# Start-up split over more engines, first steady-state trip of the delta pipeline unrolled, and re-based `l_xT` counts in the linear recurrence

A Trainium2 kernel in raw Bass, reviewed for correctness before it was run.

## The reference

~~~python
import numpy as np
import jax
import jax.numpy as jnp
def _softmax(x, axis=-1):
    return jax.nn.softmax(x, axis=axis)
def _gelu(x):
    return jax.nn.gelu(x, approximate=True)
def _silu(x):
    return jax.nn.silu(x)
def _sigmoid(x):
    return jax.nn.sigmoid(x)
def _layernorm(x, axis=-1, eps=1e-05):
    m = jnp.mean(x, axis=axis, keepdims=True)
    v = jnp.var(x, axis=axis, keepdims=True)
    return (x - m) / jnp.sqrt(v + eps)
def _scatter_add(tgt, idx, src, axis=0):
    return tgt.at[idx].add(src)
def _segment_sum(src, seg, n):
    return jax.ops.segment_sum(src, seg, n)
kernel_name = 'mk_hybrid_d1_jaxref_r8_0636eb'
def setup_inputs(seed: int=0):
    np.random.seed(seed)
    _w = jnp.asarray
    def _L0_attn_a_setup():
        import jax, jax.numpy as jnp
        import numpy as np
        from jax.scipy.linalg import solve_triangular
        H = 4
        CHUNK = 64
        NORM_EPS = 1e-05
        def _l2norm(x):
            return x / jnp.clip(jnp.linalg.norm(x, axis=-1, keepdims=True), 1e-12)
        def _deltanet_forward(hidden_states, conv_w, Wq, Wk, Wv, Wb, Wg, norm_w, Wo):
            B, L, D = hidden_states.shape
            Kc = conv_w.shape[1]
            dqh = Wq.shape[1] // H
            dvh = Wv.shape[1] // H
            xp = jnp.pad(hidden_states, ((0, 0), (Kc - 1, 0), (0, 0)))
            h = sum((conv_w[:, i] * xp[:, i:i + L, :] for i in range(Kc)))
            h = jax.nn.silu(h)
            q = (h @ Wq).reshape(B, L, H, dqh).transpose(0, 2, 1, 3)
            k = (h @ Wk).reshape(B, L, H, dqh).transpose(0, 2, 1, 3)
            v = (h @ Wv).reshape(B, L, H, dvh).transpose(0, 2, 1, 3)
            q = _l2norm(q)
            k = _l2norm(k)
            beta = jax.nn.sigmoid(h @ Wb).transpose(0, 2, 1)
            qm = q.reshape(B * H, L, dqh)
            km = k.reshape(B * H, L, dqh)
            vm = v.reshape(B * H, L, dvh)
            bm = beta.reshape(B * H, L)
            Nc = L // CHUNK
            eye = jnp.eye(CHUNK, dtype=q.dtype)
            def per_head(qh, kh, vh, bh):
                qs = qh.reshape(Nc, CHUNK, dqh)
                ks_ = kh.reshape(Nc, CHUNK, dqh)
                vs = vh.reshape(Nc, CHUNK, dvh)
                bs = bh.reshape(Nc, CHUNK)
                def step(S, xs):
                    qc, kc, vc, bc = xs
                    kb = kc * bc[:, None]
                    A = jnp.tril(kb @ kc.T, -1)
                    U = solve_triangular(eye + A, vc * bc[:, None] - kb @ S, lower=True)
                    o = qc @ S + jnp.tril(qc @ kc.T) @ U
                    return (S + kc.T @ U, o)
                S0 = jnp.zeros((dqh, dvh), qh.dtype)
                _, o = jax.lax.scan(step, S0, (qs, ks_, vs, bs))
                return o.reshape(L, dvh)
            o = jax.vmap(per_head)(qm, km, vm, bm)
            o = o.reshape(B, H, L, dvh).transpose(0, 2, 1, 3)
            g = (h @ Wg).reshape(B, L, H, dvh)
            rms = o * jax.lax.rsqrt(jnp.mean(o * o, axis=-1, keepdims=True) + NORM_EPS)
            out = rms * norm_w * (g * jax.nn.sigmoid(g))
            return out.reshape(B, L, H * dvh) @ Wo
        key = jax.random.key(seed)
        ks = jax.random.split(key, 9)
        B, L, D = (4, 512, 128)
        dk, dv = (64, 128)
        s = 0.02
        return {'hidden_states': jax.random.normal(ks[0], (B, L, D), jnp.float32), 'conv_w': jax.random.normal(ks[1], (D, 4), jnp.float32) * 0.2, 'Wq': jax.random.normal(ks[2], (D, dk), jnp.float32) * s, 'Wk': jax.random.normal(ks[3], (D, dk), jnp.float32) * s, 'Wv': jax.random.normal(ks[4], (D, dv), jnp.float32) * s, 'Wb': jax.random.normal(ks[5], (D, H), jnp.float32) * s, 'Wg': jax.random.normal(ks[6], (D, dv), jnp.float32) * s, 'norm_w': jnp.ones((dv // H,), jnp.float32), 'Wo': jax.random.normal(ks[7], (dv, D), jnp.float32) * s}
    _L0_attn_a_in = _L0_attn_a_setup()
    def _L0_attn_b_setup():
        import jax, jax.numpy as jnp
        import numpy as np
        B, L, H, U = (4, 512, 128, 128)
        key = jax.random.key(seed)
        k0, k1, k2, k3 = jax.random.split(key, 4)
        inputs = jax.random.normal(k0, (B, L, H), dtype=jnp.float32)
        W_rkv = jax.random.normal(k1, (H, 3 * U), dtype=jnp.float32) / np.sqrt(H)
        b_rkv = jnp.zeros((3 * U,), dtype=jnp.float32)
        W_o = jax.random.normal(k2, (U, H), dtype=jnp.float32) / np.sqrt(U)
        b_o = jnp.zeros((H,), dtype=jnp.float32)
        r_min, r_max = (0.9, 0.999)
        u = jax.random.uniform(k3, (U,), dtype=jnp.float32)
        nu_log = jnp.log(-0.5 * jnp.log(u * (r_max ** 2 - r_min ** 2) + r_min ** 2))
        gamma_log = jnp.zeros((U,), dtype=jnp.float32)
        return {'inputs': inputs, 'W_rkv': W_rkv, 'b_rkv': b_rkv, 'W_o': W_o, 'b_o': b_o, 'nu_log': nu_log, 'gamma_log': gamma_log}
    _L0_attn_b_in = _L0_attn_b_setup()
    def _L0_ffn_setup():
        import math
        import jax, jax.numpy as jnp
        import numpy as np
        TOP_K = 2
        _GELU_C = math.sqrt(2.0 / math.pi)
        def gelu_new(x):
            return 0.5 * x * (1.0 + jnp.tanh(_GELU_C * (x + 0.044715 * x * x * x)))
        key = jax.random.key(seed)
        ks = jax.random.split(key, 6)
        B, T, C, E, H = (2, 256, 128, 8, 512)
        s_in = 1.0 / math.sqrt(C)
        s_hid = 1.0 / math.sqrt(H)
        return {'x': jax.random.normal(ks[0], (B, T, C), dtype=jnp.float32), 'router_w': jax.random.normal(ks[1], (E, C), dtype=jnp.float32) * s_in, 'w_fc': jax.random.normal(ks[2], (E, C, H), dtype=jnp.float32) * s_in, 'b_fc': jax.random.normal(ks[3], (E, H), dtype=jnp.float32) * 0.02, 'w_proj': jax.random.normal(ks[4], (E, H, C), dtype=jnp.float32) * s_hid, 'b_proj': jax.random.normal(ks[5], (E, C), dtype=jnp.float32) * 0.02}
    _L0_ffn_in = _L0_ffn_setup()
    _d = {'L0_attn_a_hidden_states': _L0_attn_a_in['hidden_states'], 'L0_attn_a_conv_w': _L0_attn_a_in['conv_w'], 'L0_attn_a_Wq': _L0_attn_a_in['Wq'], 'L0_attn_a_Wk': _L0_attn_a_in['Wk'], 'L0_attn_a_Wv': _L0_attn_a_in['Wv'], 'L0_attn_a_Wb': _L0_attn_a_in['Wb'], 'L0_attn_a_Wg': _L0_attn_a_in['Wg'], 'L0_attn_a_norm_w': _L0_attn_a_in['norm_w'], 'L0_attn_a_Wo': _L0_attn_a_in['Wo'], 'L0_attn_b_W_rkv': _L0_attn_b_in['W_rkv'], 'L0_attn_b_b_rkv': _L0_attn_b_in['b_rkv'], 'L0_attn_b_W_o': _L0_attn_b_in['W_o'], 'L0_attn_b_b_o': _L0_attn_b_in['b_o'], 'L0_attn_b_nu_log': _L0_attn_b_in['nu_log'], 'L0_attn_b_gamma_log': _L0_attn_b_in['gamma_log'], 'L0_ffn_router_w': _L0_ffn_in['router_w'], 'L0_ffn_w_fc': _L0_ffn_in['w_fc'], 'L0_ffn_b_fc': _L0_ffn_in['b_fc'], 'L0_ffn_w_proj': _L0_ffn_in['w_proj'], 'L0_ffn_b_proj': _L0_ffn_in['b_proj']}
    _x0 = _d['L0_attn_a_hidden_states']
    _d['L0_attn_a_hidden_states'] = jax.random.normal(jax.random.fold_in(jax.random.key(seed), 1), (8, 1024, 128), dtype=_x0.dtype)
    del _x0
    return _d
def reference(L0_attn_a_hidden_states, L0_attn_a_conv_w, L0_attn_a_Wq, L0_attn_a_Wk, L0_attn_a_Wv, L0_attn_a_Wb, L0_attn_a_Wg, L0_attn_a_norm_w, L0_attn_a_Wo, L0_attn_b_W_rkv, L0_attn_b_b_rkv, L0_attn_b_W_o, L0_attn_b_b_o, L0_attn_b_nu_log, L0_attn_b_gamma_log, L0_ffn_router_w, L0_ffn_w_fc, L0_ffn_b_fc, L0_ffn_w_proj, L0_ffn_b_proj):
    def _L0_attn_a_ref(hidden_states, conv_w, Wq, Wk, Wv, Wb, Wg, norm_w, Wo):
        import jax, jax.numpy as jnp
        import numpy as np
        from jax.scipy.linalg import solve_triangular
        H = 4
        CHUNK = 64
        NORM_EPS = 1e-05
        def _l2norm(x):
            return x / jnp.clip(jnp.linalg.norm(x, axis=-1, keepdims=True), 1e-12)
        def _deltanet_forward(hidden_states, conv_w, Wq, Wk, Wv, Wb, Wg, norm_w, Wo):
            B, L, D = hidden_states.shape
            Kc = conv_w.shape[1]
            dqh = Wq.shape[1] // H
            dvh = Wv.shape[1] // H
            xp = jnp.pad(hidden_states, ((0, 0), (Kc - 1, 0), (0, 0)))
            h = sum((conv_w[:, i] * xp[:, i:i + L, :] for i in range(Kc)))
            h = jax.nn.silu(h)
            q = (h @ Wq).reshape(B, L, H, dqh).transpose(0, 2, 1, 3)
            k = (h @ Wk).reshape(B, L, H, dqh).transpose(0, 2, 1, 3)
            v = (h @ Wv).reshape(B, L, H, dvh).transpose(0, 2, 1, 3)
            q = _l2norm(q)
            k = _l2norm(k)
            beta = jax.nn.sigmoid(h @ Wb).transpose(0, 2, 1)
            qm = q.reshape(B * H, L, dqh)
            km = k.reshape(B * H, L, dqh)
            vm = v.reshape(B * H, L, dvh)
            bm = beta.reshape(B * H, L)
            Nc = L // CHUNK
            eye = jnp.eye(CHUNK, dtype=q.dtype)
            def per_head(qh, kh, vh, bh):
                qs = qh.reshape(Nc, CHUNK, dqh)
                ks_ = kh.reshape(Nc, CHUNK, dqh)
                vs = vh.reshape(Nc, CHUNK, dvh)
                bs = bh.reshape(Nc, CHUNK)
                def step(S, xs):
                    qc, kc, vc, bc = xs
                    kb = kc * bc[:, None]
                    A = jnp.tril(kb @ kc.T, -1)
                    U = solve_triangular(eye + A, vc * bc[:, None] - kb @ S, lower=True)
                    o = qc @ S + jnp.tril(qc @ kc.T) @ U
                    return (S + kc.T @ U, o)
                S0 = jnp.zeros((dqh, dvh), qh.dtype)
                _, o = jax.lax.scan(step, S0, (qs, ks_, vs, bs))
                return o.reshape(L, dvh)
            o = jax.vmap(per_head)(qm, km, vm, bm)
            o = o.reshape(B, H, L, dvh).transpose(0, 2, 1, 3)
            g = (h @ Wg).reshape(B, L, H, dvh)
            rms = o * jax.lax.rsqrt(jnp.mean(o * o, axis=-1, keepdims=True) + NORM_EPS)
            out = rms * norm_w * (g * jax.nn.sigmoid(g))
            return out.reshape(B, L, H * dvh) @ Wo
        return _deltanet_forward(hidden_states, conv_w, Wq, Wk, Wv, Wb, Wg, norm_w, Wo)
    def _L0_attn_b_ref(inputs, W_rkv, b_rkv, W_o, b_o, nu_log, gamma_log):
        import jax, jax.numpy as jnp
        import numpy as np
        B, L, H, U = (4, 512, 128, 128)
        rkv = jnp.einsum('blh,hu->blu', inputs, W_rkv) + b_rkv
        r, k, v = jnp.split(rkv, 3, axis=-1)
        r = jax.nn.sigmoid(r)
        k = jnp.exp(k)
        kv = k * v
        u = jnp.concatenate([kv, k], axis=-1)
        nu = jnp.exp(jnp.concatenate([nu_log, nu_log]))
        gamma = jnp.exp(nu_log + gamma_log) - 1.0
        lam = jnp.exp(-nu)
        a = jnp.broadcast_to(lam, u.shape)
        def combine(c1, c2):
            a1, x1 = c1
            a2, x2 = c2
            return (a1 * a2, x1 * a2 + x2)
        _, y = jax.lax.associative_scan(combine, (a, u), axis=1)
        u1, u2 = jnp.split(y, 2, axis=-1)
        x = (u1 + gamma * kv) / (u2 + gamma * k + 1e-06) * r
        return jnp.einsum('blu,uh->blh', x, W_o) + b_o
    def _L0_ffn_ref(x, router_w, w_fc, b_fc, w_proj, b_proj):
        import math
        import jax, jax.numpy as jnp
        import numpy as np
        TOP_K = 2
        _GELU_C = math.sqrt(2.0 / math.pi)
        def gelu_new(x):
            return 0.5 * x * (1.0 + jnp.tanh(_GELU_C * (x + 0.044715 * x * x * x)))
        B, T, C = x.shape
        E = router_w.shape[0]
        N = B * T
        xf = x.reshape(N, C)
        logits = xf @ router_w.T
        probs = jax.nn.softmax(logits, axis=-1)
        topk_probs, topk_idx = jax.lax.top_k(probs, TOP_K)
        topk_probs = topk_probs / jnp.sum(topk_probs, axis=-1, keepdims=True)
        combine = jnp.zeros((N, E), dtype=x.dtype).at[jnp.arange(N)[:, None], topk_idx].add(topk_probs)
        h = gelu_new(jnp.einsum('nc,ech->neh', xf, w_fc) + b_fc)
        out = jnp.einsum('neh,ehc->nec', h, w_proj) + b_proj
        y = jnp.einsum('nec,ne->nc', out, combine)
        return y.reshape(B, T, C)
    x = L0_attn_a_hidden_states
    x = x + _L0_attn_a_ref(_layernorm(x, axis=-1), L0_attn_a_conv_w, L0_attn_a_Wq, L0_attn_a_Wk, L0_attn_a_Wv, L0_attn_a_Wb, L0_attn_a_Wg, L0_attn_a_norm_w, L0_attn_a_Wo)
    x = x + _L0_ffn_ref(_layernorm(x, axis=-1), L0_ffn_router_w, L0_ffn_w_fc, L0_ffn_b_fc, L0_ffn_w_proj, L0_ffn_b_proj)
    x = x + _L0_attn_b_ref(_layernorm(x, axis=-1), L0_attn_b_W_rkv, L0_attn_b_b_rkv, L0_attn_b_W_o, L0_attn_b_b_o, L0_attn_b_nu_log, L0_attn_b_gamma_log)
    x = x + _L0_ffn_ref(_layernorm(x, axis=-1), L0_ffn_router_w, L0_ffn_w_fc, L0_ffn_b_fc, L0_ffn_w_proj, L0_ffn_b_proj)
    return x
_drawn_inputs = setup_inputs
def setup_inputs(seed=0):
    import zlib
    import numpy as np
    out = dict(_drawn_inputs(seed))
    spreads = {'L0_attn_a_norm_w': (1.0, 0.6),
     'L0_attn_b_b_rkv': (0.0, 0.1),
     'L0_attn_b_b_o': (0.0, 0.1),
     'L0_attn_b_gamma_log': (0.0, 2.0)}
    factors = {'L0_attn_a_Wb': 27.591}
    for name, (base, spread) in spreads.items():
        noise = np.random.default_rng([zlib.crc32(name.encode()), seed]).standard_normal(out[name].shape)
        drawn = base * np.exp(spread * noise) if base else spread * noise
        out[name] = jnp.asarray(drawn.astype(out[name].dtype))
    for name, factor in factors.items():
        out[name] = (out[name] * factor).astype(out[name].dtype)
    return out
~~~

## The kernel before

This version passed the check below.

Parts that the change does not touch are left out, as marked.

~~~python
from contextlib import ExitStack
import concourse.bass as bass
from concourse import mybir
F32 = mybir.dt.float32
F32R = mybir.dt.float32r
U32 = mybir.dt.uint32
ALU = mybir.AluOpType
ACT = mybir.ActivationFunctionType
AXX = mybir.AxisListType.X
P = 128
D = 128
HEADS = 4
DK = 16
DKP = 32
DV = 32
RH = DV + DK
C = 32
Q = P // C
SUB = 16
LN_EPS = 1e-5
RMS_EPS = 1e-5
NORM_MIN_SQ = 1e-24
E_CONST = 2.718281828459045
def bc(ap, axis, n):
    v = ap.unsqueeze(axis)
    shape = list(v.shape)
    shape[axis] = n
    return v.to_broadcast(shape)
class Chain:
# ... lines 30 to 38 left out
    def wait(self, k=None):
        self.eng.wait_ge(self.sem, self.base + (self.k if k is None else k))
    def enter(self, i, per):
        self.done, self.per, self.k = self.base + self.k, per, 0
        self.base = i * per + self.done
    def leave(self, n):
        assert self.k == self.per, f"{self.k} links in the body, {self.per} stated"
        self.base, self.k = self.done + n * self.per, 0
def hybrid_kernel(nc, ap, out, phases=4):
    B, L, _ = ap["hidden"].shape
    NB = B * L // P
    BPB = L // P
    E, _, HID = ap["w_fc"].shape
    HC = HID // P
    GB = 4
    GT = GB * P
    NG = NB // GB
    GPB = BPB // GB
    assert GPB == 2
    NPROJ = 2 * HEADS * DK + 2 * HEADS * DV + HEADS
    KW = HEADS * DK
    KQ, V0, G0, B0 = 2 * HEADS * DK, 2 * HEADS * DK, 2 * HEADS * DK + HEADS * DV, NPROJ - HEADS
    ctx = ExitStack()
    with ctx:
        delta_ctx = ExitStack()
        def sb(name, shape, dt=F32):
            return ctx.enter_context(nc.sbuf_tensor(name, [P] + shape, dt))
        def sb1(name, shape, dt=F32):
            return delta_ctx.enter_context(nc.sbuf_tensor(name, [P] + shape, dt))
        def sem(name):
            return ctx.enter_context(nc.semaphore(name))
        ps = ctx.enter_context(nc.psum_tensor("ps", [P, 8, 512], F32))
# ... lines 71 to 112 left out
        R = sb1("R", [BPB, HEADS, RH])
# ... lines 114 to 135 left out
        NS = 8
        A = sb1("A", [NS, KW])
        S = sb1("S", [NS, HEADS * DV])
# ... lines 139 to 184 left out
        SEMS = {}
# ... lines 186 to 190 left out
        out_v = out.rearrange("b (n p) c -> p (b n) c", p=P)
        x_v = ap["hidden"].rearrange("b (n p) c -> b p n c", p=P)
        NCH = BPB * Q
        NPAIR = BPB // 2
        L_VAR, L_RSTD, L_Y, L_T, L_CONV = 1, 2, 4, 9, 32
        A_PROJ, A_NORM, A_KN, A_R, A_KQT, A_GRAM = 0, 8, 20, 22, 26, 33
        B_COPY, B_PBD, B_INV, B_TC, B_TBD, B_CKN = 16, 20, 1, 32, 33, 31
        B_APPLY, C_APPLY = ((0, 35), (1, 38)), ((2, 9), (3, 12))
        C_NORMW, C_POST = (5, 24), (17, 33)
        SLOTS = C_POST[-1] + 9
        BK_O, BK_P, BK_B, BK_A = 4, 5, 6, 7
        def spread(act, ring, src, count):
            for q in range(Q):
                r = slice(C * q, C * q + C)
                ins = act.copy(ring[r, :, :, r], src[r])
            ins.then_inc(count, 1)
        N_W = 18
        @block.sync
        def _(sp):
            sp.dma_start(x[:, 0:BPB, :], x_v[0]).then_inc(s("x_in"), 16)
            kw = HEADS * DK
            vw = HEADS * DV
            loads = [
                (conv_w[:, :], ap["conv_w"]),
                (w_all[:, 0:kw], ap["Wk"]), (w_all[:, kw:2 * kw], ap["Wq"]),
                (w_all[:, V0:V0 + vw], ap["Wv"]), (w_all[:, G0:G0 + vw], ap["Wg"]),
                (w_all[:, B0:NPROJ], ap["Wb"]), (wo[:, :], ap["Wo"]),
                (normw[:, :], ap["norm_w"].partition_broadcast(P)),
                (w_rkv[:, :], ap["W_rkv"]), (b_rkv[:, :], ap["b_rkv"].rearrange("(t p) -> p t", p=P)),
                (w_o[:, :], ap["W_o"]), (bo_row[0:1, :], ap["b_o"].rearrange("(a n) -> a n", a=1)),
                (nu_col[:, :], ap["nu_log"].rearrange("(p a) -> p a", a=1)),
                (ga_col[:, :], ap["gamma_log"].rearrange("(p a) -> p a", a=1)),
                (router[0:E, :], ap["router_w"]),
                (bfc_rows[0:E * HC, :], ap["b_fc"].rearrange("e (c p) -> (e c) p", p=P)),
                (b_pr2[0:E, :], ap["b_proj"]), (b_pr2[E:2 * E, :], ap["b_proj"]),
            ]
            assert len(loads) == N_W
            with nc.allow_non_contiguous_dma(reason="a few hundred 4-byte elements, once"):
                for dst, src in loads:
                    sp.dma_start(dst, src).then_inc(s("w_in"), 16)
            sp.wait_ge(s("x_in"), 16)
            for b in range(1, B):
                sp.dma_start(x[:, b * BPB:(b + 1) * BPB, :], x_v[b]).then_inc(s("x_in"), 16)
                sp.wait_ge(s("x_in"), 16 * (b + 1))
            if phases >= 2:
                sp.wait_ge(s("phase_done"), 1)
                for e in range(E):
                    sp.dma_start(w_fc[:, e, :], ap["w_fc"][e]).then_inc(s("fc_in"), 16)
                    sp.dma_start(w_pr[:, e * HC:(e + 1) * HC, :], ap["w_proj"][e].rearrange("(c p) n -> p c n", p=P))\
                        .then_inc(s("pr_in"), 16)
                    sp.wait_ge(s("fc_in"), 16 * e + 16)
                    sp.wait_ge(s("pr_in"), 16 * e + 16)
            if phases >= 4:
                with sp.Fori(0, NG) as g:
                    sp.wait_ge(s("moe1_x"), g + 1)
                    sp.dma_start(out_v[:, bass.ds(g * GB, GB), :], x[:, bass.ds(g * GB, GB), :]).then_inc(s("stored"), 16)
            else:
                sp.wait_ge(s("phase_done"), phases)
                with sp.Fori(0, NG) as g:
                    sp.dma_start(out_v[:, bass.ds(g * GB, GB), :], x[:, bass.ds(g * GB, GB), :]).then_inc(s("stored"), 16)
            sp.wait_ge(s("stored"), 16 * NG)
        @block.gpsimd
        def _(pool):
            ch = Chain(pool, s("pool_chain"))
            pool.memset(ident[:, :], 0.0)
            pool.memset(neg_half[:, :], -0.5)
            pool.memset(e_col[:, :], E_CONST)
            pool.memset(ones_row[:, :], 1.0)
            pool.memset(yT[:, 0:3], 0.0)
            pool.memset(kn[:, :, :, :], 0.0)
            pool.memset(qn[:, :, :, :], 0.0)
            for v in (A, S, qpT):
                pool.memset(v[:, :, :], 0.0)
            pool.memset(t_p[:, :, :], 0.0)
            pool.memset(m_p[:, :], 1.0)
            for v in (t_bd, p_bd):
                pool.memset(v[:, :, :, :], 0.0)
            ch.link(pool.memset(bd[:, :], 1.0))
            pool.affine_select(out=ident[:, :], in_=ident[:, :], compare_op=ALU.not_equal, fill=1.0,
                               base=0, pattern=[[-1, P]], channel_multiplier=1)
            t_diag = t_p[:, :, :]
            pool.affine_select(out=t_diag, in_=t_diag, compare_op=ALU.not_equal, fill=1.0,
                               base=0, pattern=[[1, C], [-1, C]], channel_multiplier=0)
            pool.iota(iota8[:, :], pattern=[[1, E]], base=0, channel_multiplier=0,
                      allow_small_or_imprecise_dtypes=True)
            by_head = bd[:, :].rearrange("p (h d) -> p h d", h=HEADS)
            ch.link(pool.affine_select(out=by_head, in_=by_head, compare_op=ALU.is_ge, fill=0.0,
                                       base=0, pattern=[[-DK, HEADS], [0, DV]], channel_multiplier=1))
            ch.link(pool.affine_select(out=by_head, in_=by_head, compare_op=ALU.is_ge, fill=0.0,
# ... lines 280 to 284 left out
            ch.link(ins)
            ch.eng.sem_inc(s("consts"), 1)
            pool.wait_ge(s("w_in"), 16 * N_W)
            pool.tensor_tensor(lam[:, 2:3], e_col[:, :], nu_col[:, :], ALU.pow)
            ch.link(pool.tensor_tensor(lam[:, 1:2], nu_col[:, :], ga_col[:, :], ALU.add))
            ch.link(pool.tensor_scalar(lam[:, 2:3], lam[:, 2:3], -1.0, None, ALU.mult))
            ch.link(pool.tensor_tensor(lam[:, 1:2], e_col[:, :], lam[:, 1:2], ALU.pow))
            pool.tensor_scalar(lam[:, 1:2], lam[:, 1:2], -1.0, None, ALU.add)
            pool.tensor_tensor(lam[:, 0:1], e_col[:, :], lam[:, 2:3], ALU.pow)
            pool.tensor_scalar(half_br[:, :], b_rkv[:, 0:1], 0.5, None, ALU.mult).then_inc(s("lam_ready"), 1)
            def carry_wait(k, done, count):
                pool.wait_ge(done, count)
                pool.tensor_tensor(pool_unused[:, k:k + 1], e_col[:, :], e_col[:, :], ALU.mult)
            def stage_l(b, t):
                if t == L_RSTD:
                    pool.wait_ge(s("d_var"), b + 1)
                    pool.tensor_tensor(rstd[:, :], rstd[:, :], neg_half[:, 0:BPB], ALU.pow).then_inc(s("d_rstd"), 1)
            def stage_a(b, t):
                if t == A_NORM + 5:
                    pool.wait_ge(s("d_ss"), b + 1)
                    pool.tensor_tensor(rn[:, :, :], ss[:, :, :],
                                       neg_half[:, 0:2 * HEADS * BPB].rearrange("p (n h) -> p n h", n=BPB),
                                       ALU.pow).then_inc(s("d_rn"), 1)
            def stage_b(b, t):
                if t == 0:
                    pool.wait_ge(s("d_kqv"), (b + 1) * BPB)
# ... lines 311 to 313 left out
                if t == B_COPY:
# ... lines 315 to 317 left out
                    carry_wait(3, s("d_bkq"), b)
                    pool.tensor_copy(b_kn[:, :, :].rearrange("p n (h d) -> p n h d", h=HEADS), kn[:, :, :, 0:DK])
                    pool.tensor_copy(b_qn[:, :, :].rearrange("p n (h d) -> p n h d", h=HEADS), qn[:, :, :, 0:DK])\
                        .then_inc(s("d_bkq"), 1)
                if t == B_CKN:
# ... lines 323 to 325 left out
                    pool.tensor_copy(c_kn[:, :, :], b_kn[:, :, :])\
                        .then_inc(s("d_ckn"), 1)
            def stage_c(b, t):
                if t == 0:
                    pool.wait_ge(s("d_mgs"), b + 1)
# ... lines 331 to 333 left out
                for half, t0 in enumerate(C_POST):
# ... lines 335 to 338 left out
                    if t == t0 + 2:
                        pool.wait_ge(s("d_oss"), b * GPB + half + 1)
                        pool.tensor_tensor(ro[:, half], ro[:, half], neg_half[:, 0:GB * HEADS], ALU.pow)\
                            .then_inc(s("d_ro"), 1)
            for t in range(SLOTS):
                stage_l(0, t)
            for t in range(SLOTS):
                stage_a(0, t)
                stage_l(1, t)
            for t in range(SLOTS):
                stage_b(0, t)
                stage_a(1, t)
                stage_l(2, t)
            with pool.Fori(0, B - 3) as i:
                for t in range(SLOTS):
                    stage_c(i, t)
                    stage_b(i + 1, t)
                    stage_a(i + 2, t)
                    stage_l(i + 3, t)
            for t in range(SLOTS):
                stage_c(B - 3, t)
                stage_b(B - 2, t)
                stage_a(B - 1, t)
            for t in range(SLOTS):
                stage_c(B - 2, t)
                stage_b(B - 1, t)
            for t in range(SLOTS):
                stage_c(B - 1, t)
            def moe_pool(m):
                with pool.Fori(0, NG) as g:
                    pool.wait_ge(s(f"moe{m}_var"), g + 1)
                    pool.tensor_tensor(rstd[:, 0:GB], rstd[:, 0:GB], neg_half[:, 0:GB], ALU.pow)\
# ... lines 371 to 373 left out
            if phases >= 3:
                pool.wait_ge(s("phase_done"), 2)
                pool.memset(l_const[:, 1:2], 0.5)
                pool.memset(l_const[:, 0:1], 1e-6).then_inc(s("l_consts"), 1)
                with pool.Fori(0, B) as b:
                    pool.wait_ge(s("l_var"), b + 1)
                    pool.tensor_tensor(rstd[:, :], rstd[:, :], neg_half[:, 0:BPB], ALU.pow).then_inc(s("l_rstd"), 1)
# ... lines 381 to 383 left out
        def _(ve):
# ... lines 385 to 389 left out
                    ins = ve.bn_stats(stats[:, j, :], x[:, bass.ds(n0 + j, 1), :].rearrange("p a c -> p (a c)"))
                ch.link(ins)
                carry_wait()
                for j in range(nb):
                    ins = ve.bn_aggr(mv[:, j, :], stats[:, j, :])
                ch.link(ins)
                ve.tensor_scalar(rstd[:, 0:nb], mv[:, 0:nb, 1], LN_EPS, None, ALU.add).then_inc(s(var_sem), 1)
            def normalise(n0, nb, rstd_sem, rstd_at, y_sem):
                ve.wait_ge(s(rstd_sem), rstd_at)
                for j in range(nb):
                    ve.tensor_scalar(y[:, j, :], x[:, bass.ds(n0 + j, 1), :].rearrange("p a c -> p (a c)"),
                                     mv[:, j, 0:1], rstd[:, j:j + 1], ALU.subtract, ALU.mult).then_inc(s(y_sem), 1)
            ve.wait_ge(s("consts"), 1)
            ve.wait_ge(s("w_in"), 16 * N_W)
            LINKS_A, LINKS_B, LINKS_C = 2 + 2 * 3 + 2 + 1, 2 * (C - 1), 2 * 2
            marks = {}
            def stage_l(b, t):
                if t == L_VAR:
                    ve.wait_ge(s("x_in"), 16 * b + 16)
                    variances(b * BPB, BPB, "d_var")
                if t == L_Y:
                    normalise(b * BPB, BPB, "d_rstd", b + 1, "d_y")
                half, k = divmod(t - L_CONV, 4)
                if 0 <= half < GPB:
                    cv = hT[:, half * GT:(half + 1) * GT]
                    src = yT[:, half * GT + k:half * GT + k + GT]
                    if k == 0:
                        ve.wait_ge(s("d_yT"), b * GPB + GPB)
                        marks["conv"] = ch.mark(ve.tensor_scalar(cv, src, conv_w[:, 0:1], None, ALU.mult))
                    else:
                        ch.wait(marks["conv"])
                        ins = ve.scalar_tensor_tensor(cv, src, conv_w[:, k:k + 1], cv, ALU.mult, ALU.add)
                        if k < 3:
                            marks["conv"] = ch.mark(ins)
                        else:
                            ins.then_inc(s("d_conv"), 1)
            def stage_a(b, t):
                for half in range(GPB):
                    hb = slice(half * GB, (half + 1) * GB)
# ... lines 429 to 432 left out
                if t == A_NORM + 4:
                    ch.wait(marks["ss"])
                    ve.tensor_scalar(ss[:, :, :], ss[:, :, :], NORM_MIN_SQ, None, ALU.max).then_inc(s("d_ss"), 1)
                for k, (dst, c0, h0) in enumerate(((kn, 0, 0), (qn, HEADS * DK, HEADS))):
                    if t == A_KN + k:
                        ve.wait_ge(s("d_rn"), b + 1)
                        ve.wait_ge(s("d_bkq"), b)
                        ve.tensor_tensor(dst[:, :, :, 0:DK],
                                         kqv[:, :, c0:c0 + HEADS * DK].rearrange("p n (h d) -> p n h d", d=DK),
                                         bc(rn[:, :, h0:h0 + HEADS], 3, DK), ALU.mult).then_inc(s("d_kn"), 1)
# ... lines 443 to 458 left out
                if 0 <= n < BPB:
# ... lines 460 to 463 left out
                    ve.tensor_tensor(gp[:, n], ps[:, 0:HEADS, C:2 * C], bc(m_p[:, :], 1, HEADS),
                                     ALU.mult).then_inc(s("d_gp"), 1)
            def row_of_inverse(b, t, step):
                i = t - B_INV + 1
                if t == 0 and step == 0:
# ... lines 469 to 484 left out
                if 1 <= i < C and step == 1:
# ... lines 486 to 490 left out
                    marks["row"] = ch.mark(ins)
            def stage_b(b, t):
                if t == B_TC:
                    ch.wait(marks["row"])
                    ve.transpose(t_c.rearrange("p n h i -> p i (n h)"), t_p[:, :, :]).then_inc(s("d_inv"), 1)
                apply(b, t, B_APPLY)
            def apply(b, t, pairs):
                for p, t0 in pairs:
                    if t == t0 + 1:
# ... lines 500 to 503 left out
                        ve.tensor_tensor(qp[:, :, :].rearrange("p n (h d) -> p n h d", h=HEADS), b_qn[:, pair, :].rearrange("p n (h d) -> p n h d", h=HEADS),
                                         puw[:, pair, :, DV:RH], ALU.subtract).then_inc(s("d_qp"), 1)
            def states(b, t):
                if t == 0:
                    ve.memset(S[0:KW, 0, :], 0.0).then_inc(s("d_S"), 1)
                c = t - 1
                if 0 <= c < NCH - 1:
# ... lines 511 to 516 left out
                    ve.tensor_tensor(S[0:KW, (c + 1) % NS, :], ps[0:KW, c % Q, P:2 * P], bd[0:KW, :], ALU.mult)\
                        .then_inc(s("d_S"), 1)
            def stage_c(b, t):
                apply(b, t, C_APPLY)
                for c in range(Q) if t == 0 else [t + 2] if 2 <= t and t + 2 < NCH else []:
# ... lines 522 to 543 left out
                                                               ALU.mult))
                    if t == t0 + 5:
                        ch.wait(marks["gs"])
                        ve.wait_ge(s("d_ro"), b * GPB + half + 1)
                        ve.tensor_tensor(o[:, blocks, :].rearrange("p n (h d) -> p (n h) d", d=DV), gs4,
                                         bc(ro[:, half], 2, DV), ALU.mult).then_inc(s("d_og"), 1)
                    if t == t0 + 8:
                        ve.wait_ge(s("d_out"), b * GPB + half + 1)
                        xg = x[:, bass.ds(b * BPB + half * GB, GB), :]
                        ve.tensor_tensor(xg, xg, ps[:, BK_P, :].rearrange("p (n c) -> p n c", n=GB), ALU.add)\
                            .then_inc(s("d_x"), 1)
            for t in range(SLOTS):
                stage_l(0, t)
            for t in range(SLOTS):
                stage_a(0, t)
                stage_l(1, t)
            for t in range(SLOTS):
                row_of_inverse(0, t, 0)
                row_of_inverse(0, t, 1)
                stage_b(0, t)
                stage_a(1, t)
                stage_l(2, t)
            with ve.Fori(0, B - 3) as i:
                ch.enter(i, LINKS_C + LINKS_B + LINKS_A)
                for t in range(SLOTS):
                    row_of_inverse(i + 1, t, 0)
                    states(i, t)
                    row_of_inverse(i + 1, t, 1)
                    stage_c(i, t)
                    stage_b(i + 1, t)
                    stage_a(i + 2, t)
                    stage_l(i + 3, t)
                ch.leave(B - 3)
            for t in range(SLOTS):
                row_of_inverse(B - 2, t, 0)
                states(B - 3, t)
                row_of_inverse(B - 2, t, 1)
                stage_c(B - 3, t)
                stage_b(B - 2, t)
                stage_a(B - 1, t)
            for t in range(SLOTS):
                row_of_inverse(B - 1, t, 0)
                states(B - 2, t)
                row_of_inverse(B - 1, t, 1)
                stage_c(B - 2, t)
                stage_b(B - 1, t)
            for t in range(SLOTS):
                states(B - 1, t)
                stage_c(B - 1, t)
            ve.wait_ge(s("d_x"), GPB * B)
            ve.sem_inc(s("phase_done"), 1)
            def split_weights():
                ch.link(ve.tensor_tensor(sel_col[0:2 * E, :], ident[0:2 * E, 0:E], ident[0:2 * E, E:2 * E], ALU.add))
# ... lines 597 to 605 left out
            def moe_vector(m):
# ... lines 607 to 635 left out
                LINKS_ROUTE, LINKS_LN, LINKS_HID = 9, 2, E
# ... lines 637 to 716 left out
            def linrec_vector():
# ... lines 718 to 724 left out
                def batch(b, p, first=False, last=False):
# ... lines 726 to 748 left out
                    if not first:
                        ve.wait_ge(s("l_out"), b * GPB)
                    ve.tensor_tensor(l_x, l_u1, l_r[p], ALU.mult).then_inc(s("l_xT"), 1)
                LINKS = 2 + 2 + 1 + 2
                variances(0, BPB, "l_var")
                normalise(0, BPB, "l_rstd", 1, "l_y")
                batch(0, 0, first=True)
                with ve.Fori(0, (B - 2) // 2) as i:
                    ch.enter(i, 2 * LINKS)
                    batch(2 * i + 1, 1)
                    batch(2 * i + 2, 0)
                    ch.leave((B - 2) // 2)
                batch(B - 1, 1, last=True)
                residual(B - 1)
                ve.wait_ge(s("l_x"), GPB * (B + 1))
                ve.sem_inc(s("phase_done"), 1)
            if phases >= 3:
                linrec_vector()
            if phases >= 4:
                moe_vector(1)
        @block.scalar
        def _(act):
            act.wait_ge(s("setup_T"), 1)
            act.copy(routerT[:, :], ps[:, 0, 0:E])
            act.copy(bfcT[:, :], ps[:, 0, 128:128 + E * HC]).then_inc(s("setup_sb"), 1)
            def stage_l(b, t):
                for half in range(GPB):
                    if t == L_T + half:
                        act.wait_ge(s("d_T"), b * GPB + half + 1)
                        act.copy(yT[:, 3 + half * GT:3 + (half + 1) * GT], ps[:, BK_A, :]).then_inc(s("d_yT"), 1)
                    if t == L_CONV + 4 * half + 4:
                        act.wait_ge(s("d_conv"), b * GPB + half + 1)
                        h = hT[:, half * GT:(half + 1) * GT]
                        act.activation(h, h, ACT.Silu).then_inc(s("d_h"), 1)
            def stage_a(b, t):
                n = t - A_PROJ
                if 0 <= n < BPB:
# ... lines 786 to 801 left out
                if 0 <= p < NPAIR:
                    act.wait_ge(s("d_kqT"), b * NPAIR + p + 1)
                    act.copy(kqT[:, 2 * p:2 * p + 2], ps[:, BK_A, :].rearrange("p (n z t) -> p n z t", n=2, z=2))\
                        .then_inc(s("d_kqTs"), 1)
            def stage_b(b, t):
                if t == B_COPY:
                    act.wait_ge(s("d_R"), b + 1)
# ... lines 809 to 821 left out
            def apply(b, t, pairs):
                for p, t0 in pairs:
# ... lines 824 to 839 left out
                    if t == t0 + 2:
                        act.wait_ge(s("d_qT"), b * NPAIR + p + 1)
                        if later:
                            act.wait_ge(s("d_qs"), taken * BPB + some)
                        act.copy(qpT[0:KW, 2 * p, :], ps[0:KW, BK_B, 0:P])
                        act.copy(qpT[0:KW, 2 * p + 1, :], ps[KW:2 * KW, BK_B, 0:P]).then_inc(s("d_qTs"), 1)
            def stage_c(b, t):
                apply(b, t, C_APPLY)
                for half, t0 in enumerate(C_POST):
# ... lines 849 to 852 left out
                    if t == t0 + 6:
                        act.wait_ge(s("d_oT"), b * GPB + half + 1)
                        act.copy(oT[:, :], ps[:, BK_P, :]).then_inc(s("d_oTs"), 1)
            for t in range(SLOTS):
                stage_l(0, t)
            for t in range(SLOTS):
                stage_a(0, t)
                stage_l(1, t)
            for t in range(SLOTS):
                stage_b(0, t)
                stage_a(1, t)
                stage_l(2, t)
            with act.Fori(0, B - 3) as i:
                for t in range(SLOTS):
                    stage_c(i, t)
                    stage_b(i + 1, t)
                    stage_a(i + 2, t)
                    stage_l(i + 3, t)
            for t in range(SLOTS):
                stage_c(B - 3, t)
                stage_b(B - 2, t)
                stage_a(B - 1, t)
            for t in range(SLOTS):
                stage_c(B - 2, t)
                stage_b(B - 1, t)
            for t in range(SLOTS):
                stage_c(B - 1, t)
            def moe_scalar(m):
                def sm(name):
# ... lines 882 to 894 left out
                def group(g, p, first=False, last=False):
# ... lines 896 to 915 left out
                    if not last:
                        weights(g + 1)
                act.sem_inc(sm("hid"), HC)
                act.sem_inc(sm("lo"), HC)
                act.sem_inc(sm("pr"), 2)
                if m == 0:
                    for e in range(E):
# ... lines 923 to 931 left out
                group(0, 0, first=True)
                with act.Fori(0, (NG - 2) // 2) as i:
                    group(2 * i + 1, 1)
                    group(2 * i + 2, 0)
                group(NG - 1, 1, last=True)
            if phases >= 2:
                act.wait_ge(s("phase_done"), 1)
                moe_scalar(0)
            def linrec_scalar():
                def batch(b, p):
                    for half in range(GPB):
                        act.wait_ge(s("l_T"), b * GPB + half + 1)
                        act.copy(l_yT[:, half * GT:(half + 1) * GT], ps[:, half, :]).then_inc(s("l_yT"), 1)
                    for half in range(GPB):
                        hs = slice(half * GT, half * GT + GT)
                        act.wait_ge(s("l_rkv"), b * GPB + half + 1)
                        if half == 0 and not (type(b) is int and b < 2):
                            act.wait_ge(s("l_xT"), b - 1)
                        act.activation(l_k[p][:, hs], ps[:, 3 + 3 * half, :], ACT.Exp, bias=b_rkv[:, 1:2]).then_inc(s("l_k"), 1)
                        act.activation(l_r[p][:, hs], ps[:, 2 + 3 * half, :], ACT.Tanh, bias=half_br[:, :], scale=0.5)\
                            .then_inc(s("l_t"), 1)
                    act.wait_ge(s("l_t"), (b + 1) * GPB)
                    act.activation(l_r[p], l_r[p], ACT.Identity, bias=l_const[:, 1:2], scale=0.5).then_inc(s("l_r"), 1)
                    act.wait_ge(s("l_den"), b + 1)
                    act.activation(l_u2, l_u2, ACT.Identity, bias=l_const[:, 0:1]).then_inc(s("l_eps"), 1)
                act.wait_ge(s("l_consts"), 1)
                batch(0, 0)
                with act.Fori(0, (B - 2) // 2) as i:
                    batch(2 * i + 1, 1)
                    batch(2 * i + 2, 0)
                batch(B - 1, 1)
            if phases >= 3:
                act.wait_ge(s("phase_done"), 2)
                linrec_scalar()
            if phases >= 4:
                moe_scalar(1)
        @block.tensor
        def _(pe):
            pe.wait_ge(s("consts"), 1)
            pe.wait_ge(s("w_in"), 16 * N_W)
            pe.transpose(ps[:, 0, 0:E], router[0:E, :], ident[0:E, 0:E])
            pe.transpose(ps[:, 0, 128:128 + E * HC], bfc_rows[0:E * HC, :], ident[0:E * HC, 0:E * HC])\
                .then_inc(s("setup_T"), 1)
            pe.wait_ge(s("setup_sb"), 1)
            def stage_l(b, t):
                half = t - L_T
                if 0 <= half < GPB:
                    for j in range(GB):
                        pe.wait_ge(s("d_y"), b * BPB + half * GB + j + 1)
                        pe.wait_ge(s("d_yT"), b * GPB + half)
                        pe.wait_ge(s("d_kqv"), b * BPB)
                        ins = pe.transpose(ps[:, BK_A, j * P:(j + 1) * P], y[:, half * GB + j, :], ident[:, :])
                    ins.then_inc(s("d_T"), 1)
            def stage_a(b, t):
                n = t - A_PROJ
                if 0 <= n < BPB:
# ... lines 988 to 996 left out
                if 0 <= p < NPAIR:
# ... lines 998 to 1000 left out
                    for j in range(2):
                        for z, v in enumerate((kn, qn)):
                            ins = pe.transpose(ps[:, BK_A, (2 * j + z) * P:(2 * j + z + 1) * P],
                                               v[:, 2 * p + j].rearrange("p h d -> p (h d)"), ident[:, :])
                    ins.then_inc(s("d_kqT"), 1)
                n = t - A_GRAM
                if 0 <= n < BPB:
# ... lines 1008 to 1016 left out
                    ins.then_inc(s("d_gram"), 1)
            def stage_b(b, t):
                apply(b, t, B_APPLY)
            def apply(b, t, pairs):
                for p, t0 in pairs:
# ... lines 1022 to 1039 left out
                    if t == t0 + 2:
                        pe.wait_ge(s("d_qp"), b * NPAIR + p + 1)
                        pe.transpose(ps[:, BK_B, 0:P], qp[:, :, :].rearrange("p n c -> p (n c)"), ident[:, :])\
                            .then_inc(s("d_qT"), 1)
            def stage_c(b, t):
                apply(b, t, C_APPLY)
                def prepare(c):
# ... lines 1047 to 1068 left out
                if 0 <= n < BPB and k == 0:
# ... lines 1070 to 1072 left out
                    for q in range(Q):
                        r = slice(C * q, C * q + C)
                        ins = pe.matmul(ps[r, BK_O, 0:P], qpT[:, n, r], S[:, (Q * n + q) % NS, :],
                                        start=True, stop=True, skip_group_check=True)
                    ins.then_inc(s("d_qs"), 1)
                for half, t0 in enumerate(C_POST):
# ... lines 1079 to 1084 left out
                    if t == t0 + 7:
                        pe.wait_ge(s("d_oTs"), b * GPB + half + 1)
                        for j in range(GB):
                            ins = pe.matmul(ps[:, BK_P, j * P:(j + 1) * P], oT[:, j * P:(j + 1) * P], wo[:, :],
                                            start=True, stop=True)
                        ins.then_inc(s("d_out"), 1)
            for t in range(SLOTS):
                stage_l(0, t)
            for t in range(SLOTS):
                stage_a(0, t)
                stage_l(1, t)
            for t in range(SLOTS):
                stage_b(0, t)
                stage_a(1, t)
                stage_l(2, t)
            with pe.Fori(0, B - 3) as i:
                for t in range(SLOTS):
                    stage_c(i, t)
                    stage_b(i + 1, t)
                    stage_a(i + 2, t)
                    stage_l(i + 3, t)
            for t in range(SLOTS):
                stage_c(B - 3, t)
                stage_b(B - 2, t)
                stage_a(B - 1, t)
            for t in range(SLOTS):
                stage_c(B - 2, t)
                stage_b(B - 1, t)
            for t in range(SLOTS):
                stage_c(B - 1, t)
            def moe_tensor(m):
                def sm(name):
# ... lines 1117 to 1202 left out
                group(0, 0, first=True)
                with pe.Fori(0, (NG - 2) // 2) as i:
                    group(2 * i + 1, 1)
                    group(2 * i + 2, 0)
# ... lines 1207 to 1209 left out
            def linrec_tensor():
                def front(b):
# ... lines 1212 to 1215 left out
                            pe.wait_ge(s("l_y"), b * BPB + half * GB + j + 1)
                            ins = pe.transpose(ps[:, half, j * P:(j + 1) * P], y[:, half * GB + j, :], ident[:, :])
                        ins.then_inc(s("l_T"), 1)
                    for half in range(GPB):
                        pe.wait_ge(s("l_yT"), b * GPB + half + 1)
                        if not (type(b) is int and b == 0):
                            pe.wait_ge(s("l_kv"), (b - 1) * GPB + half + 1)
                        for t in (1, 0, 2):
                            ins = pe.matmul(ps[:, 2 + 3 * half + t, :], w_rkv[:, t * D:(t + 1) * D],
                                            l_yT[:, half * GT:(half + 1) * GT], start=True, stop=True)
                        ins.then_inc(s("l_rkv"), 1)
                def project(b, ahead):
                    pe.wait_ge(s("l_xT"), b + 1)
                    for half in range(GPB):
                        if ahead:
                            pe.wait_ge(s("l_yT"), (b + 1) * GPB + half + 1)
                        for j in range(GB):
                            n = half * GB + j
                            cols = slice(j * D, (j + 1) * D)
                            pe.matmul(ps[:, half, cols], ones_row[0:1, :], bo_row[0:1, :], start=True, stop=False)
                            ins = pe.matmul(ps[:, half, cols], l_x[:, n * P:(n + 1) * P], w_o[:, :], start=False, stop=True)
                        ins.then_inc(s("l_out"), 1)
                pe.sem_inc(s("l_x"), GPB)
                front(0)
                with pe.Fori(0, B - 1) as b:
                    front(b + 1)
                    project(b, True)
# ... lines 1243 to 1247 left out
_NAMES = {
    "hidden": "L0_attn_a_hidden_states", "conv_w": "L0_attn_a_conv_w", "Wq": "L0_attn_a_Wq",
    "Wk": "L0_attn_a_Wk", "Wv": "L0_attn_a_Wv", "Wb": "L0_attn_a_Wb", "Wg": "L0_attn_a_Wg",
    "norm_w": "L0_attn_a_norm_w", "Wo": "L0_attn_a_Wo", "W_rkv": "L0_attn_b_W_rkv",
    "b_rkv": "L0_attn_b_b_rkv", "W_o": "L0_attn_b_W_o", "b_o": "L0_attn_b_b_o",
    "nu_log": "L0_attn_b_nu_log", "gamma_log": "L0_attn_b_gamma_log", "router_w": "L0_ffn_router_w",
    "w_fc": "L0_ffn_w_fc", "b_fc": "L0_ffn_b_fc", "w_proj": "L0_ffn_w_proj", "b_proj": "L0_ffn_b_proj",
}
PHASES = 4
def kernel(**inputs):
    import numpy as np
    import concourse.bacc as bacc
    from concourse.bass_utils import run_bass_kernel_spmd
    nc = bacc.Bacc("TRN2", target_bir_lowering=False, num_devices=1)
    arrays, aps = {}, {}
    for short, name in _NAMES.items():
        a = np.ascontiguousarray(inputs[name])
        arrays[f"in_{short}"] = a
        aps[short] = nc.dram_tensor(f"in_{short}", a.shape, F32, kind="ExternalInput").ap()
    out = nc.dram_tensor("out_x", inputs[_NAMES["hidden"]].shape, F32, kind="ExternalOutput").ap()
# ... lines 1268 to 1271 left out
~~~

## The change

The change shortens the kernel's prologue. Ten of the eighteen weight loads move to the Activation queue, seven large zero fills move from GpSimd to the Vector engine, and the Vector engine starts the first layernorm before constants and weights are in. The first trip of the four-stage delta loop becomes straight-line code on four engines, so the loop runs from 1 and its register-valued wait counts no longer start from trip 0. In the recurrence, `l_xT` gets one initial increment from the Scalar engine, and its waits move up by one, so the looped wait there is never for zero.

~~~diff
--- before.py
+++ after.py
@@ -215,17 +215,9 @@
                 (w_all[:, 0:kw], ap["Wk"]), (w_all[:, kw:2 * kw], ap["Wq"]),
                 (w_all[:, V0:V0 + vw], ap["Wv"]), (w_all[:, G0:G0 + vw], ap["Wg"]),
                 (w_all[:, B0:NPROJ], ap["Wb"]), (wo[:, :], ap["Wo"]),
                 (normw[:, :], ap["norm_w"].partition_broadcast(P)),
-                (w_rkv[:, :], ap["W_rkv"]), (b_rkv[:, :], ap["b_rkv"].rearrange("(t p) -> p t", p=P)),
-                (w_o[:, :], ap["W_o"]), (bo_row[0:1, :], ap["b_o"].rearrange("(a n) -> a n", a=1)),
-                (nu_col[:, :], ap["nu_log"].rearrange("(p a) -> p a", a=1)),
-                (ga_col[:, :], ap["gamma_log"].rearrange("(p a) -> p a", a=1)),
-                (router[0:E, :], ap["router_w"]),
-                (bfc_rows[0:E * HC, :], ap["b_fc"].rearrange("e (c p) -> (e c) p", p=P)),
-                (b_pr2[0:E, :], ap["b_proj"]), (b_pr2[E:2 * E, :], ap["b_proj"]),
             ]
-            assert len(loads) == N_W
             with nc.allow_non_contiguous_dma(reason="a few hundred 4-byte elements, once"):
                 for dst, src in loads:
                     sp.dma_start(dst, src).then_inc(s("w_in"), 16)
             sp.wait_ge(s("x_in"), 16)
@@ -256,16 +248,10 @@
             pool.memset(neg_half[:, :], -0.5)
             pool.memset(e_col[:, :], E_CONST)
             pool.memset(ones_row[:, :], 1.0)
             pool.memset(yT[:, 0:3], 0.0)
-            pool.memset(kn[:, :, :, :], 0.0)
-            pool.memset(qn[:, :, :, :], 0.0)
-            for v in (A, S, qpT):
-                pool.memset(v[:, :, :], 0.0)
             pool.memset(t_p[:, :, :], 0.0)
             pool.memset(m_p[:, :], 1.0)
-            for v in (t_bd, p_bd):
-                pool.memset(v[:, :, :, :], 0.0)
             ch.link(pool.memset(bd[:, :], 1.0))
             pool.affine_select(out=ident[:, :], in_=ident[:, :], compare_op=ALU.not_equal, fill=1.0,
                                base=0, pattern=[[-1, P]], channel_multiplier=1)
             t_diag = t_p[:, :, :]
@@ -348,9 +334,14 @@
             for t in range(SLOTS):
                 stage_b(0, t)
                 stage_a(1, t)
                 stage_l(2, t)
-            with pool.Fori(0, B - 3) as i:
+            for t in range(SLOTS):
+                stage_c(0, t)
+                stage_b(1, t)
+                stage_a(2, t)
+                stage_l(3, t)
+            with pool.Fori(1, B - 3) as i:
                 for t in range(SLOTS):
                     stage_c(i, t)
                     stage_b(i + 1, t)
                     stage_a(i + 2, t)
@@ -398,10 +389,13 @@
                 ve.wait_ge(s(rstd_sem), rstd_at)
                 for j in range(nb):
                     ve.tensor_scalar(y[:, j, :], x[:, bass.ds(n0 + j, 1), :].rearrange("p a c -> p (a c)"),
                                      mv[:, j, 0:1], rstd[:, j:j + 1], ALU.subtract, ALU.mult).then_inc(s(y_sem), 1)
-            ve.wait_ge(s("consts"), 1)
-            ve.wait_ge(s("w_in"), 16 * N_W)
+            for v in (A, S, qpT):
+                ve.memset(v[:, :, :], 0.0)
+            for v in (kn, qn, t_bd, p_bd):
+                ins = ve.memset(v[:, :, :, :], 0.0)
+            ins.then_inc(s("consts"), 1)
             LINKS_A, LINKS_B, LINKS_C = 2 + 2 * 3 + 2 + 1, 2 * (C - 1), 2 * 2
             marks = {}
             def stage_l(b, t):
                 if t == L_VAR:
@@ -552,8 +546,11 @@
                         xg = x[:, bass.ds(b * BPB + half * GB, GB), :]
                         ve.tensor_tensor(xg, xg, ps[:, BK_P, :].rearrange("p (n c) -> p n c", n=GB), ALU.add)\
                             .then_inc(s("d_x"), 1)
             for t in range(SLOTS):
+                if t == L_CONV:
+                    ve.wait_ge(s("consts"), 2)
+                    ve.wait_ge(s("w_in"), 16 * N_W)
                 stage_l(0, t)
             for t in range(SLOTS):
                 stage_a(0, t)
                 stage_l(1, t)
@@ -562,19 +559,27 @@
                 row_of_inverse(0, t, 1)
                 stage_b(0, t)
                 stage_a(1, t)
                 stage_l(2, t)
-            with ve.Fori(0, B - 3) as i:
-                ch.enter(i, LINKS_C + LINKS_B + LINKS_A)
+            for t in range(SLOTS):
+                row_of_inverse(1, t, 0)
+                states(0, t)
+                row_of_inverse(1, t, 1)
+                stage_c(0, t)
+                stage_b(1, t)
+                stage_a(2, t)
+                stage_l(3, t)
+            with ve.Fori(1, B - 3) as i:
+                ch.enter(i - 1, LINKS_C + LINKS_B + LINKS_A)
                 for t in range(SLOTS):
                     row_of_inverse(i + 1, t, 0)
                     states(i, t)
                     row_of_inverse(i + 1, t, 1)
                     stage_c(i, t)
                     stage_b(i + 1, t)
                     stage_a(i + 2, t)
                     stage_l(i + 3, t)
-                ch.leave(B - 3)
+                ch.leave(B - 4)
             for t in range(SLOTS):
                 row_of_inverse(B - 2, t, 0)
                 states(B - 3, t)
                 row_of_inverse(B - 2, t, 1)
@@ -767,8 +772,20 @@
             if phases >= 4:
                 moe_vector(1)
         @block.scalar
         def _(act):
+            loads = [
+                (w_rkv[:, :], ap["W_rkv"]), (b_rkv[:, :], ap["b_rkv"].rearrange("(t p) -> p t", p=P)),
+                (w_o[:, :], ap["W_o"]), (bo_row[0:1, :], ap["b_o"].rearrange("(a n) -> a n", a=1)),
+                (nu_col[:, :], ap["nu_log"].rearrange("(p a) -> p a", a=1)),
+                (ga_col[:, :], ap["gamma_log"].rearrange("(p a) -> p a", a=1)),
+                (router[0:E, :], ap["router_w"]),
+                (bfc_rows[0:E * HC, :], ap["b_fc"].rearrange("e (c p) -> (e c) p", p=P)),
+                (b_pr2[0:E, :], ap["b_proj"]), (b_pr2[E:2 * E, :], ap["b_proj"]),
+            ]
+            with nc.allow_non_contiguous_dma(reason="a few hundred 4-byte elements, once"):
+                for dst, src in loads:
+                    act.dma_start(dst, src).then_inc(s("w_in"), 16)
             act.wait_ge(s("setup_T"), 1)
             act.copy(routerT[:, :], ps[:, 0, 0:E])
             act.copy(bfcT[:, :], ps[:, 0, 128:128 + E * HC]).then_inc(s("setup_sb"), 1)
             def stage_l(b, t):
@@ -861,9 +878,14 @@
             for t in range(SLOTS):
                 stage_b(0, t)
                 stage_a(1, t)
                 stage_l(2, t)
-            with act.Fori(0, B - 3) as i:
+            for t in range(SLOTS):
+                stage_c(0, t)
+                stage_b(1, t)
+                stage_a(2, t)
+                stage_l(3, t)
+            with act.Fori(1, B - 3) as i:
                 for t in range(SLOTS):
                     stage_c(i, t)
                     stage_b(i + 1, t)
                     stage_a(i + 2, t)
@@ -945,17 +967,18 @@
                     for half in range(GPB):
                         hs = slice(half * GT, half * GT + GT)
                         act.wait_ge(s("l_rkv"), b * GPB + half + 1)
                         if half == 0 and not (type(b) is int and b < 2):
-                            act.wait_ge(s("l_xT"), b - 1)
+                            act.wait_ge(s("l_xT"), b)
                         act.activation(l_k[p][:, hs], ps[:, 3 + 3 * half, :], ACT.Exp, bias=b_rkv[:, 1:2]).then_inc(s("l_k"), 1)
                         act.activation(l_r[p][:, hs], ps[:, 2 + 3 * half, :], ACT.Tanh, bias=half_br[:, :], scale=0.5)\
                             .then_inc(s("l_t"), 1)
                     act.wait_ge(s("l_t"), (b + 1) * GPB)
                     act.activation(l_r[p], l_r[p], ACT.Identity, bias=l_const[:, 1:2], scale=0.5).then_inc(s("l_r"), 1)
                     act.wait_ge(s("l_den"), b + 1)
                     act.activation(l_u2, l_u2, ACT.Identity, bias=l_const[:, 0:1]).then_inc(s("l_eps"), 1)
                 act.wait_ge(s("l_consts"), 1)
+                act.sem_inc(s("l_xT"), 1)
                 batch(0, 0)
                 with act.Fori(0, (B - 2) // 2) as i:
                     batch(2 * i + 1, 1)
                     batch(2 * i + 2, 0)
@@ -966,9 +989,9 @@
             if phases >= 4:
                 moe_scalar(1)
         @block.tensor
         def _(pe):
-            pe.wait_ge(s("consts"), 1)
+            pe.wait_ge(s("consts"), 2)
             pe.wait_ge(s("w_in"), 16 * N_W)
             pe.transpose(ps[:, 0, 0:E], router[0:E, :], ident[0:E, 0:E])
             pe.transpose(ps[:, 0, 128:128 + E * HC], bfc_rows[0:E * HC, :], ident[0:E * HC, 0:E * HC])\
                 .then_inc(s("setup_T"), 1)
@@ -1096,9 +1119,14 @@
             for t in range(SLOTS):
                 stage_b(0, t)
                 stage_a(1, t)
                 stage_l(2, t)
-            with pe.Fori(0, B - 3) as i:
+            for t in range(SLOTS):
+                stage_c(0, t)
+                stage_b(1, t)
+                stage_a(2, t)
+                stage_l(3, t)
+            with pe.Fori(1, B - 3) as i:
                 for t in range(SLOTS):
                     stage_c(i, t)
                     stage_b(i + 1, t)
                     stage_a(i + 2, t)
@@ -1224,9 +1252,9 @@
                             ins = pe.matmul(ps[:, 2 + 3 * half + t, :], w_rkv[:, t * D:(t + 1) * D],
                                             l_yT[:, half * GT:(half + 1) * GT], start=True, stop=True)
                         ins.then_inc(s("l_rkv"), 1)
                 def project(b, ahead):
-                    pe.wait_ge(s("l_xT"), b + 1)
+                    pe.wait_ge(s("l_xT"), b + 2)
                     for half in range(GPB):
                         if ahead:
                             pe.wait_ge(s("l_yT"), (b + 1) * GPB + half + 1)
                         for j in range(GB):
~~~

## The check

The check is the build for the chip, then a run in the instruction-level simulator with its race detector on. The run must end, and the outputs must be finite and agree with the reference within bounds. The ways it can end:

A. it passes
B. a data race: two accesses to the same memory (SBUF, PSUM or DRAM) that nothing orders, a PSUM bank conflict among them
C. a semaphore race: a wait that different increments can meet, or an increment or clear that is not ordered with a wait and can change what the wait sees
D. deadlock or hang: instructions wait on each other for ever, whether the build finds the cycle, the simulator stops, or the run times out
E. NaN or inf turns up in an output or on the way
F. wrong values: finite, but they differ from the reference by more than the check allows
G. a read of memory that was never written or still holds another tile's data, or an access out of bounds
H. the build refuses the kernel: no space, an operand or instruction that the hardware rules do not allow, or a check of the builder such as low-precision accumulation
I. the chip stops the program with an error

## The review, before the run

**Weight loads.** SP keeps 8 entries (conv_w, Wk, Wq, Wv, Wg, Wb, Wo, norm_w). The Activation queue gets 10. The sum is 18, so `w_in` still ends at 288 = `16 * N_W`. All visible waits ask for the full total. The Trainium skill's page "DMA: Bandwidth & Descriptors" warns that partial counts on a shared semaphore prove nothing, but no partial count is used. The Activation DMAs are issued before `act.wait_ge(s("setup_T"), 1)`, so no cycle arises. Scalar later reads `b_rkv` under an order that comes from PE's `w_in` wait through `setup_T`.

**`consts`.** It now has two increments: Pool's `sem_inc`, and Vector's on the last memset, `p_bd`. Both visible waiters, PE and Vector, ask for 2, so neither increment alone can release them. No visible wait for 1 remains.

**Moved memsets.** A, S, qpT, kn, qn, t_bd and p_bd are all still filled.
- Vector's later writes to kn, qn and S follow its own wait for `consts` 2.
- Scalar's writes to qpT and its `spread` writes follow `setup_T`, which PE raises after `consts` 2.
- Pool reads kn and qn only behind counts that come from Vector's later work.
- The single increment on the last memset relies on in-order completion, as Pool's former fill list did.

**Later Vector wait.** In the first `stage_l(0, t)` pass only `L_VAR` = 1 and `L_Y` = 4 run before `L_CONV` = 32. For t < 32, `divmod(t - L_CONV, 4)` gives a negative half, so no convolution runs. The early work uses x (behind `x_in`), stats, mv, rstd and y. Pool's `rstd` power reads `neg_half`, which Pool filled itself. `yT[:, 0:3]`, `conv_w`, `t_p` and `m_p` are first needed at or after the wait.

The Vector form of `carry_wait()` inside `variances` is not shown. Pool's form reads `e_col`. If Vector's form also reads a Pool-filled constant, that read at t = 1 is now unordered with the memset. This place deserves the least trust.

**Unrolled trip.** With B = 8 the loop ran i = 0..4. Now trip 0 is written out and `Fori(1, B - 3)` runs i = 1..4. Pool, Vector, Scalar and PE all do the same, and each copy calls stages 0, 1, 2, 3 in the loop's order. Vector also keeps `row_of_inverse(1, t, 0)`, `states(0, t)`, `row_of_inverse(1, t, 1)`.

**Chain.** The unrolled trip advances `k` on the old base. `enter(i - 1, …)` makes the first looped trip start at `done + 0`. There are 4 trips of 4 + 62 + 11 = 77 links, and `leave(B - 4)` adds 4 × 77. The visible marks are set and used inside one pass, so none should cross the change of base.

**Static b = 0 in `stage_c`.** This is new: it previously saw only the loop value or 5 to 7. The guard `later` before `d_qs` may now skip a wait. For batch 0 the qpT slots have no earlier reader, so skipping is harmless. A static negative count in unseen lines is a small risk.

**`l_xT`.** Scalar adds 1 before `batch(0, 0)`. Vector's first increment depends on Scalar's batch 0, so the order is fixed.
- Scalar in batch b waits for b = 1 + (b − 1), meaning batches 0..b−2 are consumed, as before. For b = 7 that is 7 = 1 + 6.
- PE's `project(b)` waits for b + 2 = 1 + (b + 1), also as before. Vector cannot run a batch ahead, because it waits on `l_out` before rewriting `l_x`.
- The idiom already exists in `pe.sem_inc(s("l_x"), GPB)`.

**Rest.** No PSUM bank, shape, dtype or arithmetic changes. DVE memset accepts contiguous views like these; `states` already uses it on S.

Chances: A 72, B 11, C 3, D 5, E 1, F 1, G 2, H 4, I 1.

Forecast: A.

## The result

The version passed the check.

## Which parts matter

Each of these was run through the same check:

- the change without its part at lines 219 to 267 (from `(w_rkv[:, :], ap["W_rkv"]), (b_rkv[:, :], ap["b_rkv"].rearrange("(t p)`) of the kernel before: failed with a data race ("RaceCondition: Single-core race (core 0) / WRITE(kn) without proper synchronization with prior op WRITE(kn) which is DVE instruction #4, but this WRITE is only synchronized with DVE instructions through #0. / Prior Instruction I-429 : DVE Memset out=[dt.float32@kn_set:[[1024, 128], [1, 1024]]] mode=Const constant=0 ")
- the change without its part at lines 352 to 403 (from `with pool.Fori(0, B - 3) as i:`) of the kernel before: deadlocked ("DeadlockException: Deadlock detected! / simulate(): machine quiescent with 14 timeline(s) still parked — deadlock: /   core 0 I-14937: parked on DeviceAcquire { device: Engine { engine: Activation, component: WAIT_STAGE }, role: OTHER, parts: DeviceParts { mask: 65535, mode: 0 } }")
- the change without its part at lines 970 to 1228 (from `pe.wait_ge(s("consts"), 1)`) of the kernel before: failed with a semaphore race ("SemaphoreRace: PE (I-8740) waits for semaphore $108 consts >= 1, which can be met by DVE (I-415) (incremented it to 1) and also by Pool (I-160) (incremented it to 2): on hardware the wait may pass after either.")

## Why

Three left-out runs settle the start-up hand-over. The unrolled trip and the `l_xT` counts rest on reading plus the pass.

**Fills moved to Vector.** A, S, qpT, kn, qn, t_bd and p_bd must have exactly one engine filling them, because nothing orders Pool's start against Vector's.
- With Pool's fills and the full SP list kept, the check stopped on `WRITE(kn) without proper synchronization with prior op WRITE(kn) which is DVE instruction #4`. Vector's list is A, S, qpT, kn, so the fourth memset is kn.
- That run also left 28 loads on `w_in`, which would spoil a wait for 288. The fill race came first, so it shows nothing about that.

**`consts`.** Pool adds one with `ch.eng.sem_inc(s("consts"), 1)` and Vector adds one with `ins.then_inc(s("consts"), 1)`. A wait for 2 can only mean both.
- With PE's part left out, PE asked for 1, and the tool reported that this `can be met by DVE (I-415) (incremented it to 1) and also by Pool (I-160) (incremented it to 2)`. In that run Vector arrived first, so PE could have transposed against `ident` before Pool had built it.
- With lines 352 to 403 left out, Vector's fills and its increment are gone, and `consts` stops at 1. PE's first line, `pe.wait_ge(s("consts"), 2)`, never passes. The transposes that raise `setup_T` stand after that line, so Scalar's `act.wait_ge(s("setup_T"), 1)` cannot pass either. Vector's own wait for 2 at `L_CONV` is a further victim. The message names only a parked Activation timeline, so this chain is read from the code and agrees with it.

**Vector's early start.** Before the wait at `L_CONV` = 32 only `L_VAR` and `L_Y` act. `normalise` waits for `d_rstd`, which Pool raises after its own `pool.wait_ge(s("w_in"), 16 * N_W)`. Of the first layernorm, only the variances can therefore run ahead of the weights. Pool needs nothing from Vector before its `consts` increment, so there is no cycle.

**Weight loads.** 8 on SP and 10 on Activation make 18, and 18 × 16 = 288 = `16 * N_W`. The skill's page "DMA: Bandwidth & Descriptors" says only the full count shows that data has landed, and the full count is what is awaited. One entry lost between the lists would leave `w_in` at 272 and hang every waiter (not run).

**Unrolled trip and Chain.** Loop trips fall from 5 (i = 0..4) to 4 (i = 1..4). `enter(i - 1, …)` starts the first looped trip at `done`, and `leave(B - 4)` adds 4 × 77. Keeping `enter(i, …)` or `leave(B - 3)` would put Vector's waits 77 links too high, on its own chain's count, which no printed line of another engine raises, so it should hang (not run). The assert in `leave` holds the body to 77 links.

**`l_xT`.** Scalar's single `act.sem_inc(s("l_xT"), 1)` comes before batch 0. Each old target rises by one: Scalar waits for b in place of b − 1, and PE for b + 2 in place of b + 1. `project(0)` waits for 2, which is Scalar's increment plus Vector's first. Vector's next `l_x` write waits for `l_out` from `project(0)`, so the counts cannot run ahead. Raising PE's wait without Scalar's increment would stop the first projection: `project(0)` would wait for 2, while Vector's second increment waits for `l_out` from `project(0)` (not run).

**Not settled.** No run isolates the unrolled trip or the `l_xT` change. The two runs that omit Pool's or PE's unrolling failed earlier for other reasons. No timing is shown.

## On a chip

The wait for 288 asks for the full count from every load, which the skill's page "DMA: Bandwidth & Descriptors" supports on hardware. One increment on Vector's last memset stands for all seven fills; the strict FIFO queue stated on the skill's page "PSUM — Partial Sum Buffer" fits this, but no chip run is shown. Whether the start-up gets faster rests on nothing shown.

## The review in hindsight

The forecast was right. The deciding step was on `consts`: "so neither increment alone can release them". The left-out runs confirm it from both sides: a wait for 1 is ambiguous, and a wait for 2 with one increment never ends. The counts for `w_in`, for the chain and for `l_xT` agree with the pass, though no left-out run tests them one by one.

One real gap concerns the early start. The review wrote "The early work uses x (behind `x_in`), stats, mv, rstd and y." and did not say when the normalisation can run. It did not follow `d_rstd` into Pool, whose power instruction stands after `pool.wait_ge(s("w_in"), 16 * N_W)`. So y is not written until the weights are in. Tracing this is also part of showing that moving Vector's wait forms no cycle. It does not affect the letter.

The place named as least trusted, Vector's `carry_wait()`, lies in lines not printed. The race detector's silence closes it for the simulator.

## What to carry to other kernels

When a fill moves from one engine to another, delete the old fill in the same edit: two fills of one buffer on two engines that nothing orders are a write-write race even when both write zero. When a ready semaphore gains a second producer that nothing orders against the first, raise every wait to the new total. A wait left at the old count can be met by either producer, and a raised wait without the second increment never ends. When DMAs that share a semaphore and that nothing orders against each other are split over two queues, recount the total and wait only for the whole of it.
